# A change to a kernel

A Trainium2 kernel in raw Bass. Each change is traced through the code before it is run; then its result is given, and at the end why.

## The inputs

From the reference program:

~~~python
kernel_name = 'mk_vit_tower_d1_tok_img1024_r4_2a5c5e'
~~~

The reference program's inputs, by name, type and shape:

~~~text
x: float32 [64, 3, 96, 96]
L0_tok_W: float32 [768, 256]
L0_tok_b: float32 [256]
L0_tok_cls_token: float32 [1, 1, 256]
L0_tok_pos_emb: float32 [37, 256]
L0_attn_W0: float32 [256, 256]
L0_attn_Wkv: float32 [512, 256]
L0_attn_bkv: float32 [512]
L0_attn_eta: float32 []
L0_ffn_clip_x: float32 [1]
L0_ffn_clip_down: float32 [1]
L0_ffn_w_gate: float32 [704, 256]
L0_ffn_w_up: float32 [704, 256]
L0_ffn_w_down: float32 [256, 704]
~~~

## The kernel

This version passes the check below. Parts that the changes do not touch are left out, as marked.

~~~python
from contextlib import ExitStack
import numpy as np
import concourse.bass as bass
from concourse import mybir
F32 = mybir.dt.float32
F32R = mybir.dt.float32r
BF16 = mybir.dt.bfloat16
I8 = mybir.dt.int8
ALU = mybir.AluOpType
ACT = mybir.ActivationFunctionType
AX_X = mybir.AxisListType.X
AX_XY = mybir.AxisListType.XY
ABSMAX = bass.bass_isa.ReduceOp.absmax
P = 128
B = 64
D = 256
KD = D // P
FEAT = 16 * 16 * 3
KF = FEAT // P
STEPS = 37
NT = (STEPS - 1) // 2
I = 704
TAIL = I - (I // P) * P
MI = I // P + 1
NGU = 2 * I // P
TOK = 1 + NT * P
NC = 5
TC = TOK // NC
SLOTS = 6
OSLOTS = 3
EPS = 1e-5
QMAX = 127.0
ERR_SCALE = 2.0 / (B * D)
assert TC * NC == TOK and TC <= 512 and 2 * I == NGU * P and TAIL == 64
def build(nc, x, w_tok, cls_rows, pos, w0t, wvt, bias_rows, factor_row, w_gu, w_down, eye, out):
    ctx = ExitStack()
    with ctx:
        def sb(name, shape, dt=F32):
            return ctx.enter_context(nc.sbuf_tensor(name, shape, dt))
        def bank(name, dt=F32, n=512):
            return ctx.enter_context(nc.psum_tensor(name, [P, n], dt))
        def sem(name):
            return ctx.enter_context(nc.semaphore(name))
# ... lines 44 to 48 left out
        ones = sb("ones", [P, P])
        u_sb = sb("u_sb", [P, KD, D])
        wv = sb("wv", [P, KD, D])
        w0 = sb("w0", [P, KD, D])
# ... lines 53 to 118 left out
        od = sb("od", [P, OSLOTS, D])
        p_u = [bank("p_u0"), bank("p_u1")]
        p_tok = bank("p_tok")
        p_r = bank("p_r")
        p_v = bank("p_v")
# ... lines 124 to 130 left out
        g_ps = p_m[0:B, 0:B]
        gu_bank = [(p_u[0], p_u[1]), (p_r, p_v), (p_t, p_m), (p_u[0], p_u[1]), (p_r, p_v), (p_tok, p_tok)]
        dn_bank = [p_t, p_v, p_t2, p_tok, p_r, p_u[0]]
        x_in = [sem("x_in0"), sem("x_in1")]
        wtok_in = [sem("wtok_in0"), sem("wtok_in1")]
        cls_in = sem("cls_in")
        factors_in = sem("factors_in")
        btok_in = sem("btok_in")
        bvb_in = sem("bvb_in")
        ident_in = sem("ident_in")
        identb_ready = sem("identb_ready")
        wtok_hi_ready = sem("wtok_hi_ready")
        wtok_lo_ready = sem("wtok_lo_ready")
        xhi_ready = sem("xhi_ready")
        xlo_ready = sem("xlo_ready")
        xlo1_ready = sem("xlo1_ready")
        pos_rest_in = sem("pos_rest_in")
        wv_in = sem("wv_in")
        pos_in = sem("pos_in")
        pos_head_in = sem("pos_head_in")
        ffn_in = sem("ffn_in")
        sig_done = sem("sig_done")
        consts = sem("consts")
        consts_dve = sem("consts_dve")
        u_ready = sem("u_ready")
        cls_dve = sem("cls_dve")
        cls_pe = sem("cls_pe")
        cls_act = sem("cls_act")
        tok_done = sem("tok_done")
        pos_ready = sem("pos_ready")
        h_ready = sem("h_ready")
        bn1 = sem("bn1")
        mv1_ready = sem("mv1_ready")
        sd1_ready = sem("sd1_ready")
        rs1_ready = sem("rs1_ready")
        xn_ready = sem("xn_ready")
        hb_ready = sem("hb_ready")
        xc_ready = sem("xc_ready")
        t_done = sem("t_done")
        xt_ready = sem("xt_ready")
        xthi_ready = sem("xthi_ready")
        xtlo_ready = sem("xtlo_ready")
        wvhi_ready = sem("wvhi_ready")
        wvlo_ready = sem("wvlo_ready")
        g_done = sem("g_done")
        ms_ready = sem("ms_ready")
        err1_ready = sem("err1_ready")
        mix_done = sem("mix_done")
        v_done = sem("v_done")
        hv_ready = sem("hv_ready")
        r_done = sem("r_done")
        err_ready = sem("err_ready")
        u_done = sem("u_done")
        ua_ready = sem("ua_ready")
        ub_ready = sem("ub_ready")
        h2_ready = sem("h2_ready")
        h2_last = sem("h2_last")
        of_last = sem("of_last")
        bn2 = sem("bn2")
        mv2_ready = sem("mv2_ready")
        sd2_ready = sem("sd2_ready")
        rs2_ready = sem("rs2_ready")
        xn2_ready = sem("xn2_ready")
        amax_ready = sem("amax_ready")
        t2_done = sem("t2_done")
        x2t_ready = sem("x2t_ready")
        wmax_ready = sem("wmax_ready")
        wsc_ready = sem("wsc_ready")
        winv_ready = sem("winv_ready")
        wscale = sem("wscale")
        wdn8_ready = sem("wdn8_ready")
        wdnb_ready = sem("wdnb_ready")
        wdt_done = sem("wdt_done")
        wdt_ready = sem("wdt_ready")
        w8_ready = sem("w8_ready")
        wb_ready = sem("wb_ready")
        wt_done = sem("wt_done")
        wt_ready = sem("wt_ready")
        gmax_dve = sem("gmax_dve")
        gmax_all = sem("gmax_all")
        xq8_ready = sem("xq8_ready")
        xq_ready = sem("xq_ready")
        gate_done = sem("gate_done")
        up_done = sem("up_done")
        sg_ready = sem("sg_ready")
        ht_even = sem("ht_even")
        up_ready = sem("up_ready")
        ht_odd = sem("ht_odd")
        hmax_ready = sem("hmax_ready")
        hq8_ready = sem("hq8_ready")
        hq_ready = sem("hq_ready")
        cq8_ready = sem("cq8_ready")
        cq_ready = sem("cq_ready")
        cdn_done = sem("cdn_done")
        cout_dve = sem("cout_dve")
        dn_done = sem("dn_done")
        od_ready = sem("od_ready")
        of_ready = sem("of_ready")
        out_done = sem("out_done")
        cout_all = sem("cout_all")
        cout_done = sem("cout_done")
        out_t = out.rearrange("b t e -> t b e")
        pos_t = pos[1:STEPS, :].rearrange("(j s) e -> s j e", s=2)
        LOOP = (2, 12)
        HEAD = 3
        GROUP = 4
        NSTORE = NT // GROUP
        NLOOP = (LOOP[1] - LOOP[0]) // 2
        CLS_TILE = LOOP[1]
# ... lines 240 to 243 left out
            def load_x(j, slot):
                sp.dma_start(xp[:, slot], x[j]).then_inc(x_in[slot], 16)
# ... lines 246 to 249 left out
            def load_pos(first, end, signal):
                for s in range(2):
                    sp.dma_start(posb[s * B:(s + 1) * B, first:end, :],
                                 pos_t[s:s + 1, first:end].to_broadcast([B, end - first, D])).then_inc(signal, 16)
# ... lines 254 to 284 left out
                    sp.wait_ge(of_last, 1)
                sp.dma_start(out_t[2 * j + 1:2 * j + 3], h2[:, j, :]).then_inc(out_done, 16)
            sp.wait_ge(cout_done, 16)
            sp.wait_ge(out_done, 16 * (2 * NSTORE + NT - GROUP * NSTORE))
        @block.tensor
        def _(pe):
            def tok(j, s, part):
                if part == 0:
                    if isinstance(j, int) and j == 1:
                        pe.wait_ge(xlo1_ready, 1)
                    else:
                        pe.wait_ge(xlo_ready, j)
                    if not (isinstance(j, int) and j < 1):
                        pe.wait_ge(h_ready, j)
                for k in range(part * KF // 3, (part + 1) * KF // 3):
                    pe.matmul(p_tok[:, 0:D], xp_hi[:, s, k, :], wtok_hi[:, k, :], start=(k == 0), stop=False)
                    pe.matmul(p_tok[:, 0:D], xp_hi[:, s, k, :], wtok_lo[:, k, :], start=False, stop=False)
                    mm = pe.matmul(p_tok[:, 0:D], xp_lo[:, s, k, :], wtok_hi[:, k, :], start=False, stop=(k == KF - 1))
                if part == 2:
                    mm.then_inc(tok_done, 1)
            def transpose1(j, s):
                pe.wait_ge(xn_ready, j + 1)
                for k in range(KD):
                    mm = pe.transpose(t_ps[:, k, :], xn[:, s, k * P:(k + 1) * P], ident[:])
                mm.then_inc(t_done, 1)
            def gram(j, s):
                pe.wait_ge(xt_ready, j + 1)
                if not (isinstance(j, int) and j < 1):
                    pe.wait_ge(ms_ready, j)
                for k in range(KD):
                    mm = pe.matmul(g_ps, xt[:, s, k, 0:B], xt[:, s, k, B:P], start=(k == 0), stop=(k == KD - 1))
                mm.then_inc(g_done, 1)
            def mix(j, s):
                pe.wait_ge(ms_ready, j + 1)
                pe.wait_ge(err1_ready, j + 1)
                pe.matmul(p_r[:, 0:D], ms[:, s, :], err[0:B, s, :], start=False, stop=True,
                          skip_group_check=True).then_inc(mix_done, 1)
            def value(j, s):
                pe.wait_ge(xtlo_ready, j + 1)
                if not (isinstance(j, int) and j < 1):
                    pe.wait_ge(hv_ready, j)
                else:
                    pe.wait_ge(wvlo_ready, 1)
                    pe.wait_ge(cls_dve, 10)
                for k in range(KD):
                    pe.matmul(p_v[:, 0:D], xt_hi[:, s, k, :], wv_hi[:, k, :], start=(k == 0), stop=False)
                    pe.matmul(p_v[:, 0:D], xt_hi[:, s, k, :], wv_lo[:, k, :], start=False, stop=False)
                    mm = pe.matmul(p_v[:, 0:D], xt_lo[:, s, k, :], wv_hi[:, k, :], start=False, stop=(k == KD - 1))
                mm.then_inc(v_done, 1)
            def error(j, s):
                pe.wait_ge(xt_ready, j + 1)
                pe.wait_ge(ua_ready, j + 1)
                pe.wait_ge(ub_ready, j + 1)
                for k in range(KD):
                    mm = pe.matmul(p_r[:, 0:D], xt[:, s, k, :], u_sb[:, k, :], start=(k == 0), stop=(k == KD - 1),
                                   skip_group_check=True)
                mm.then_inc(r_done, 1)
            def update(j, s):
                pe.wait_ge(xc_ready, j + 1)
                pe.wait_ge(err_ready, j + 1)
                for k in range(KD):
                    mm = pe.matmul(p_u[k][:, 0:D], xc[:, s, k * P:(k + 1) * P], err[:, s, :],
                                   start=False, stop=False, skip_group_check=True)
                mm.then_inc(u_done, 1)
            def transpose2(j, s):
                pe.wait_ge(xn2_ready, j + 1)
                if not (isinstance(j, int) and j < 1):
                    pe.wait_ge(x2t_ready, j)
                if isinstance(j, int) and j == CLS_TILE:
                    pe.wait_ge(cls_dve, 15)
                    pe.wait_ge(wt_ready, NGU)
                    for k in range(KD):
                        pe.matmul(c2_ps[:, k:k + 1], c_xn2[:, k * P:(k + 1) * P], ones[0:1, 0:1], start=True, stop=True)
                for k in range(KD):
                    mm = pe.transpose(t2_ps[:, k, :], xn2[:, s, k * P:(k + 1) * P], ident[:])
                mm.then_inc(t2_done, 1)
            def turn_gu(w, s):
                pe.wait_ge(wb_ready, w + 1)
                for k in range(KD):
                    mm = pe.transpose(wt_ps[:, k, :], wgub[:, s, k * P:(k + 1) * P], identb[:])
                mm.then_inc(wt_done, 1)
            def step(j, s):
                static = isinstance(j, int)
                more = not static or j + 2 < NT
                error(j, s)
                if static and j == 0:
                    tok(j + 2, s, 0)
                transpose1(j + 1, 1 - s)
                if more and not (static and j == 0):
                    tok(j + 2, s, 0)
                mix(j, s)
                gram(j + 1, 1 - s)
                if more:
                    tok(j + 2, s, 1)
                    tok(j + 2, s, 2)
                update(j, s)
                value(j, s)
                if not static or j > 0:
                    transpose2(j - 1, 1 - s)
                if not static or 2 <= j < NGU + 2:
                    turn_gu(j - 2, s)
            def keep_clock(n, bank, moving):
                moving = moving.rearrange("p k n -> p (k n)")
                for _ in range(n):
                    pe.matmul(bank[:, 0:moving.shape[1]], ones[:], moving, start=True, stop=True)
            def tok_part(x, w, ks, start=False, stop=False):
                for k in ks:
                    mm = pe.matmul(p_tok[:, 0:D], x[:, 0, k, :], w[:, k, :], start=start and k == ks[0],
                                   stop=stop and k == ks[-1])
                return mm
# ... lines 395 to 410 left out
            for k in range(KD):
                pe.matmul(p_u[k][:, 0:D], ident[:], u_sb[:, k, :], start=True, stop=True, skip_group_check=True)
            pe.wait_ge(cls_dve, 5)
            for k in range(KD):
                mm = pe.matmul(p_t[:, k:k + 1], c_xn[:, k * P:(k + 1) * P], ones[0:1, 0:1], start=True, stop=True)
            mm.then_inc(cls_pe, 1)
            pe.wait_ge(cls_dve, 7)
            for k in range(KD):
                mm = pe.matmul(p_r[0:1, 0:D], cxt[:, k:k + 1], u_sb[:, k, :], start=(k == 0), stop=(k == KD - 1))
            mm.then_inc(cls_pe, 1)
            transpose1(0, 0)
            for k in range(KD):
                mm = pe.matmul(p_v[0:1, 0:D], cxt[:, k:k + 1], wv[:, k, :], start=(k == 0), stop=(k == KD - 1))
            mm.then_inc(cls_pe, 1)
            pe.wait_ge(cls_dve, 9)
            for k in range(KD):
                mm = pe.matmul(p_u[k][:, 0:D], c_xc[:, k * P:(k + 1) * P], c_err,
                               start=False, stop=False, skip_group_check=True)
            mm.then_inc(cls_pe, 1)
            gram(0, 0)
            tok(1, 1, 0)
# ... lines 432 to 436 left out
            with pe.Fori(1, 1 + NLOOP) as n:
                step(2 * n, 0)
                step(2 * n + 1, 1)
            for j in range(LOOP[1], NT - 2):
                step(j, j % 2)
            def turn_down(k, bank):
                pe.wait_ge(wdnb_ready, k + 1)
                dst = bank[:, :].bitcast(BF16)
                for m in range(MI):
                    w = P if m < MI - 1 else TAIL
                    mm = pe.transpose(dst[0:w, m * P:(m + 1) * P], wdnb[:, k, m * P:m * P + w], identb[:])
                mm.then_inc(wdt_done, 1)
            j = NT - 2
            error(j, 0)
            transpose1(j + 1, 1)
            pe.wait_ge(h_ready, NT)
            turn_down(0, p_tok)
            mix(j, 0)
            gram(j + 1, 1)
            value(j, 0)
            update(j, 0)
            value(j + 1, 1)
            transpose2(j - 1, 1)
            error(j + 1, 1)
            turn_down(1, p_t)
            pe.wait_ge(wscale, 5)
            pe.wait_ge(ms_ready, NT)
            pe.matmul(p_m[:, 0:D], ones[:], dscale[:].rearrange("p k n -> p (k n)"),
                      start=True, stop=True).then_inc(wdt_done, 1)
            mix(j + 1, 1)
            transpose2(j, 0)
            pe.wait_ge(wdt_ready, 1)
            keep_clock(1, p_tok, wv)
            transpose2(j + 1, 1)
            keep_clock(2, p_tok, wv)
            def gate_up(c, m, first):
                if not first:
                    left, count = ((up_ready, 3 * c - 1), (ht_even, 3 * c), (ht_even, 3 * c - 1),
                                   (ht_even, 3 * c + 1), (up_ready, 3 * c + 1), (up_ready, 3 * c))[m]
                    pe.wait_ge(left, count)
                parts = ((0, m), (1, MI - 1 + m)) if m < MI - 1 else ((0, NGU - 1),)
                for side, rows in parts:
                    for k in range(KD):
                        mm = pe.matmul(gu_bank[m][side][:, 0:TC], wgut[:, k, rows * P:(rows + 1) * P],
                                       xq[:, k, bass.ts(c, TC)], start=(k == 0), stop=(k == KD - 1))
                    if side == 0:
                        mm.then_inc(gate_done, 1)
                if m < MI - 1:
                    mm.then_inc(up_done, 1)
            pe.wait_ge(wdt_ready, 3)
            pe.wait_ge(x2t_ready, NT)
            pe.wait_ge(ub_ready, NT)
            pe.wait_ge(ua_ready, NT)
            pe.wait_ge(xq_ready, 1)
            for m in range(MI):
                gate_up(0, m, m not in (3, 4))
            with pe.Fori(1, NC) as c:
                pe.wait_ge(xq_ready, c + 1)
                for m in range(MI):
                    gate_up(c, m, False)
            def down(t, s):
                pe.wait_ge(hq_ready, t + 1)
                if not isinstance(t, int):
                    pe.wait_ge(od_ready, t - SLOTS + 1)
                for m in range(MI):
                    w = P if m < MI - 1 else TAIL
                    mm = pe.matmul(dn_bank[s][:, 0:D], hq[0:w, s, m, :], wdnt[0:w, m, :],
                                   start=(m == 0), stop=(m == MI - 1))
                mm.then_inc(dn_done, 1)
            keep_clock(7, p_t2, wv)
            pe.wait_ge(hmax_ready, NC * MI // 2 + 1)
            for t in range(SLOTS):
                down(t, t)
                if t == 2:
                    pe.wait_ge(cq_ready, 1)
                    for m in range(MI):
                        w = P if m < MI - 1 else TAIL
                        mm = pe.matmul(p_m[0:1, 0:D], cq[0:w, m:m + 1], wdnt[0:w, m, :],
                                       start=(m == 0), stop=(m == MI - 1))
                    mm.then_inc(cdn_done, 1)
            with pe.Fori(1, NT // SLOTS) as n:
                for s in range(SLOTS):
                    down(SLOTS * n + s, s)
        @block.scalar
        def _(act):
            def xt_copy(j, s):
                act.wait_ge(t_done, j + 1)
                act.activation(xt[:, s], t_ps, ACT.Copy).then_inc(xt_ready, 1)
                if not (isinstance(j, int) and j < 2):
                    act.wait_ge(v_done, j - 1)
                act.activation(xt_hi[:, s], t_ps, ACT.Copy).then_inc(xthi_ready, 1)
            def std1(j, s):
                act.wait_ge(mv1_ready, j + 1)
                act.activation(sd1[:, s], mv1[:, s, 1:2], ACT.Sqrt, bias=eps[:]).then_inc(sd1_ready, 1)
            def std2(j, s):
                act.wait_ge(mv2_ready, j + 1)
                act.activation(sd2[:, s], mv2[:, s, 1:2], ACT.Sqrt, bias=eps[:]).then_inc(sd2_ready, 1)
            def u_copy(j):
                act.wait_ge(u_done, j + 1)
                act.activation(u_sb[:, 0, :], p_u[0][:, 0:D], ACT.Copy).then_inc(ua_ready, 1)
            def ms_copy(j, s):
                act.wait_ge(g_done, j + 1)
                if not (isinstance(j, int) and j < 2):
                    act.wait_ge(mix_done, j - 1)
                act.activation(ms[:, s, B:P], g_ps, ACT.Identity, scale=negc[0:B, 0:1]).then_inc(ms_ready, 1)
            def x2t_copy(j, s):
                act.wait_ge(t2_done, j + 1)
                if isinstance(j, int) and j == CLS_TILE:
                    act.activation(x2t[:, :, 0], c2_ps, ACT.Copy)
                act.activation(x2t[:, :, bass.ds(j * P + 1, P)], t2_ps, ACT.Copy).then_inc(x2t_ready, 1)
            def x_hi(j, s):
                act.wait_ge(x_in[s], (j // 2 + 1) * 16 if isinstance(j, int) else (j - s) * 8 + 16)
                if not (isinstance(j, int) and j < 2):
                    act.wait_ge(tok_done, j - 1)
                act.activation(xp_hi[:, s], xp[:, s], ACT.Copy).then_inc(xhi_ready, 1)
            def quantise_gu(w, s):
                act.wait_ge(winv_ready, w + 1)
                act.activation(wgu8[:, s, :], wgu[:, w, :], ACT.Identity, scale=winv[:, bass.ds(w, 1)])\
                   .then_inc(w8_ready, 1)
                act.wait_ge(w8_ready, w + 1)
                act.activation(wgub[:, s, :], wgu8[:, s, :], ACT.Copy).then_inc(wb_ready, 1)
            def gu_copy(w):
                act.wait_ge(wt_done, w + 1)
                act.activation(wgut[:, :, bass.ds(w * P, P)], wt_ps, ACT.Copy).then_inc(wt_ready, 1)
            def step(j, s):
                static = isinstance(j, int)
                if not static or j > 1:
                    x2t_copy(j - 2, s)
                if not static or j + 3 < NT:
                    x_hi(j + 3, 1 - s)
                xt_copy(j + 1, 1 - s)
                if not static or 2 <= j < NGU + 2:
                    quantise_gu(j - 2, s)
                ms_copy(j + 1, 1 - s)
                if not static or j > 0:
                    std2(j - 1, 1 - s)
                u_copy(j)
                if not static or j + 2 < NT:
                    std1(j + 2, s)
                if not static or 2 <= j < NGU + 2:
                    gu_copy(j - 2)
            act.dma_start(factors[:], factor_row.to_broadcast([P, 3])).then_inc(factors_in, 16)
            act.dma_start(crow[:, 0:3, :], cls_rows).then_inc(cls_in, 16)
            act.preload_act_table(ACT.Sigmoid)
            x_hi(0, 0)
            half = KF // 2
            for k in range(2):
                act.wait_ge(wtok_in[k], 16)
                act.activation(wtok_hi[:, k * half:(k + 1) * half], wtok[:, k * half:(k + 1) * half], ACT.Copy)\
                   .then_inc(wtok_hi_ready, 1)
            act.wait_ge(factors_in, 16)
            act.activation(sig[:], clipc, ACT.Sigmoid).then_inc(sig_done, 1)
            act.preload_act_table(ACT.Sqrt)
            act.wait_ge(consts_dve, 1)
            act.wait_ge(cls_dve, 3)
            act.activation(cstat[:, 8:9], cstat[:, 7:8], ACT.Sqrt, bias=eps[0:1, :]).then_inc(cls_act, 1)
            act.wait_ge(wv_in, 32)
            act.activation(wv_hi[:], wv[:], ACT.Copy).then_inc(wvhi_ready, 1)
            act.wait_ge(consts, 1)
            act.wait_ge(consts_dve, 2)
            std1(0, 0)
            x_hi(1, 1)
            xt_copy(0, 0)
            act.wait_ge(cls_pe, 4)
            act.activation(u_sb[:, 0, :], p_u[0][:, 0:D], ACT.Copy).then_inc(ua_ready, 1)
            ms_copy(0, 0)
            x_hi(2, 0)
            std1(1, 1)
            step(0, 0)
            step(1, 1)
            with act.Fori(1, 1 + NLOOP) as n:
                step(2 * n, 0)
                step(2 * n + 1, 1)
            def down_copy(k, bank):
                act.wait_ge(wdt_done, 1 + k)
                src = bank[:, :].bitcast(BF16)
                act.activation(wdnt[:, 0:MI - 1, k * P:(k + 1) * P],
                               src[:, 0:(MI - 1) * P].rearrange("p (m n) -> p m n", n=P), ACT.Copy)
                act.activation(wdnt[0:TAIL, MI - 1, k * P:(k + 1) * P], src[0:TAIL, (MI - 1) * P:MI * P],
                               ACT.Copy).then_inc(wdt_ready, 1)
            for j in range(LOOP[1], NT - 2):
                step(j, j % 2)
                if j == LOOP[1]:
                    act.wait_ge(cls_dve, 13)
                    act.activation(cstat[:, 18:19], cstat[:, 17:18], ACT.Sqrt, bias=eps[0:1, :]).then_inc(cls_act, 1)
            x2t_copy(NT - 4, 0)
            xt_copy(NT - 1, 1)
            std2(NT - 3, 1)
            ms_copy(NT - 1, 1)
            down_copy(0, p_tok)
            u_copy(NT - 2)
            x2t_copy(NT - 3, 1)
            std2(NT - 2, 0)
            x2t_copy(NT - 2, 0)
            std2(NT - 1, 1)
            act.preload_act_table(ACT.Silu)
            x2t_copy(NT - 1, 1)
            down_copy(1, p_t)
            act.wait_ge(wdt_done, 3)
            act.activation(drow[:], p_m[:, 0:D], ACT.Copy).then_inc(wdt_ready, 1)
            act.wait_ge(xq8_ready, 1)
            act.activation(xq[:, :, 0:TC], xq8[:, :, 0:TC], ACT.Copy).then_inc(xq_ready, 1)
            def gate(c, m):
                w = P if m < MI - 1 else TAIL
                rows = m if m < MI - 1 else NGU - 1
                act.wait_ge(gate_done, MI * c + m + 1)
                if not isinstance(c, int):
                    act.wait_ge(ht_odd if m % 2 else ht_even, 3 * c + m // 2 - 2)
                act.activation(sg[0:w, m, :], gu_bank[m][0][0:w, 0:TC], ACT.Silu,
                               scale=gsc[0:w, rows:rows + 1]).then_inc(sg_ready, 1)
            def up(c, m):
                w = P if m < MI - 1 else TAIL
                if m < MI - 1:
                    act.wait_ge(up_done, (MI - 1) * c + m + 1)
                    src, scale = gu_bank[m][1][:, 0:TC], gsc[:, MI - 1 + m:MI + m]
                else:
                    src, scale = gu_bank[m][0][TAIL:P, 0:TC], gsc[TAIL:P, NGU - 1:NGU]
                act.activation(up_sb[0:w, m // 2, :], src, ACT.Identity, scale=scale).then_inc(up_ready, 1)
            def gate_up_chunk(c):
                for m in range(MI):
                    gate(c, m)
                    if m % 2:
                        up(c, m)
# ... lines 660 to 663 left out
            def hq_convert(t, s):
                act.wait_ge(hq8_ready, t + 1)
                if not isinstance(t, int):
                    act.wait_ge(dn_done, t - SLOTS + 1)
                act.activation(hq[:, s], hq8[:, s], ACT.Copy).then_inc(hq_ready, 1)
            for t in range(1, SLOTS):
                hq_convert(t, t)
# ... lines 671 to 674 left out
        def _(pool):
            def pos_add(j):
                pool.tensor_tensor(posb[:, j, :], posb[:, j, :], btok, ALU.add).then_inc(pos_ready, 1)
            def hb_add(j, s):
                pool.wait_ge(h_ready, j + 1)
                if not (isinstance(j, int) and j < 2):
                    pool.wait_ge(hv_ready, j - 1)
                pool.tensor_tensor(hb[:, s, :], h[:, s, :], bvb, ALU.add).then_inc(hb_ready, 1)
            def xc_scale(j, s):
                pool.wait_ge(consts_dve, 2)
                pool.wait_ge(xn_ready, j + 1)
                if not (isinstance(j, int) and j < 2):
                    pool.wait_ge(u_done, j - 1)
                pool.tensor_scalar(xc[:, s, :], xn[:, s, :], negc[:, 0:1], 1.0, ALU.mult, ALU.mult).then_inc(xc_ready, 1)
            def x_lo(j, s):
                pool.wait_ge(xhi_ready, j + 1)
                pool.tensor_tensor(xp_lo[:, s], xp[:, s], xp_hi[:, s].bitcast(F32), ALU.subtract)\
                    .then_inc(xlo_ready, 1)
            def h2_add(j, s):
                pool.wait_ge(hv_ready, j + 1)
                pool.wait_ge(err_ready, j + 1)
                pool.tensor_tensor(h2[:, j, :], hv[:, s, :], err[:, s, :], ALU.add).then_inc(h2_ready, 1)
            def down_convert(k):
                pool.wait_ge(wdn8_ready, k + 1)
                pool.tensor_scalar(wdnb[:, k, :], wdn8[:, k, :], 1.0, 1.0, ALU.mult, ALU.mult).then_inc(wdnb_ready, 1)
# ... lines 700 to 741 left out
            def xq_convert(c):
                pool.wait_ge(xq8_ready, c + 1)
                if c == 1:
                    pool.wait_ge(xq_ready, 1)
                pool.tensor_scalar(xq[:, :, bass.ts(c, TC)], xq8[:, :, bass.ts(c, TC)], 1.0, 1.0,
                                   ALU.mult, ALU.mult).then_inc(xq_ready, 1)
            def hidden_odd(c, i):
                w = P if i < MI // 2 - 1 else TAIL
                pool.wait_ge(up_ready, 3 * c + i + 1)
                pool.tensor_tensor(ht[0:w, 2 * i + 1, bass.ts(c, TC)], up_sb[0:w, i, :], sg[0:w, 2 * i + 1, :],
                                   ALU.mult).then_inc(ht_odd, 1)
# ... lines 753 to 762 left out
            def residual(t, s):
                pool.wait_ge(od_ready, t + 1)
                pool.tensor_tensor(h2[:, t, :], od[:, s, :], h2[:, t, :], ALU.add).then_inc(of_ready, 1)
# ... lines 766 to 777 left out
        def _(dve):
            def norm1_stats(j, s):
                dve.wait_ge(tok_done, j + 1)
                dve.wait_ge(pos_ready, j + 1)
                if not (isinstance(j, int) and j < 2):
                    dve.wait_ge(hb_ready, j - 1)
                dve.tensor_tensor(h[:, s, :], p_tok[:, 0:D], posb[:, j, :], ALU.add).then_inc(h_ready, 1)
                dve.wait_ge(h_ready, j + 1)
                dve.bn_stats(st1[:, s, :], h[:, s, :]).then_inc(bn1, 1)
            def norm1_aggr(j, s):
                dve.wait_ge(bn1, 1)
                dve.wait_ge(bn1, j + 1)
                dve.bn_aggr(mv1[:, s, :], st1[:, s, :]).then_inc(mv1_ready, 1)
            def norm1(j, s):
                dve.wait_ge(sd1_ready, j + 1)
                dve.reciprocal(rs1[:, s], sd1[:, s]).then_inc(rs1_ready, 1)
                dve.wait_ge(rs1_ready, j + 1)
                if not (isinstance(j, int) and j < 2):
                    dve.wait_ge(xc_ready, j - 1)
                dve.tensor_scalar(xn[:, s, :], h[:, s, :], mv1[:, s, 0:1], rs1[:, s], ALU.subtract, ALU.mult)\
                   .then_inc(xn_ready, 1)
            def error1(j, s):
                dve.wait_ge(r_done, j + 1)
                if not (isinstance(j, int) and j < 2):
                    dve.wait_ge(h2_ready, j - 1)
                dve.tensor_tensor(err[0:B, s, :], p_r[0:B, 0:D], bvb[0:B, :], ALU.subtract).then_inc(err1_ready, 1)
            def error2(j, s):
                dve.wait_ge(mix_done, j + 1)
                dve.tensor_tensor(err[B:P, s, :], p_r[B:P, 0:D], bvb[B:P, :], ALU.subtract).then_inc(err_ready, 1)
            def value_add(j, s):
                dve.wait_ge(v_done, j + 1)
                dve.wait_ge(hb_ready, j + 1)
                dve.tensor_tensor(hv[:, s, :], p_v[:, 0:D], hb[:, s, :], ALU.add).then_inc(hv_ready, 1)
            def norm2_stats(j, s):
                if isinstance(j, int) and j == NT - 1:
                    dve.wait_ge(h2_last, 1)
                else:
                    dve.wait_ge(h2_ready, j + 1)
                dve.bn_stats(st2[:, s, :], h2[:, j, :]).then_inc(bn2, 1)
                dve.wait_ge(bn2, 1)
                dve.wait_ge(bn2, j + 1)
                dve.bn_aggr(mv2[:, s, :], st2[:, s, :]).then_inc(mv2_ready, 1)
            def norm2(j, s):
                dve.wait_ge(sd2_ready, j + 1)
                dve.reciprocal(rs2[:, s], sd2[:, s]).then_inc(rs2_ready, 1)
                dve.wait_ge(rs2_ready, j + 1)
                if not (isinstance(j, int) and j < 2):
                    dve.wait_ge(t2_done, j - 1)
                dve.tensor_scalar(xn2[:, s, :], h2[:, j, :], mv2[:, s, 0:1], rs2[:, s], ALU.subtract, ALU.mult)\
                   .then_inc(xn2_ready, 1)
            def norm2_max(j, s):
                dve.wait_ge(xn2_ready, j + 1)
                dve.tensor_reduce(amax[:, bass.ds(j, 1)], xn2[:, s, :], AX_X, ALU.max,
                                  apply_absolute_value=True).then_inc(amax_ready, 1)
            def xt_split(j, s):
                dve.wait_ge(xthi_ready, j + 1)
                dve.tensor_tensor(xt_lo[:, s], xt[:, s], xt_hi[:, s].bitcast(F32), ALU.subtract).then_inc(xtlo_ready, 1)
            def u_copy(j):
                dve.wait_ge(u_done, j + 1)
                dve.tensor_copy(u_sb[:, 1, :], p_u[1][:, 0:D]).then_inc(ub_ready, 1)
            def gu_max(w):
                dve.tensor_reduce(wmax[:, bass.ds(w, 1)], wgu[:, w, :], AX_X, ALU.max,
                                  apply_absolute_value=True).then_inc(wmax_ready, 1)
            def gu_scale(w):
                dve.wait_ge(wmax_ready, w + 1)
                dve.tensor_scalar(wsc[:, bass.ds(w, 1)], wmax[:, bass.ds(w, 1)], 1.0 / QMAX, None, ALU.mult)\
                   .then_inc(wsc_ready, 1)
            def gu_inverse(w):
                dve.wait_ge(wsc_ready, w + 1)
                dve.reciprocal(winv[:, bass.ds(w, 1)], wsc[:, bass.ds(w, 1)]).then_inc(winv_ready, 1)
            def step(j, s):
                static = isinstance(j, int)
                weights = not static or 1 <= j < NGU + 1
                more = not static or j + 2 < NT
                error1(j, s)
                if weights:
                    gu_max(j - 1)
                if not static or j > 0:
                    norm2_stats(j - 1, 1 - s)
                error2(j, s)
                if weights:
                    gu_scale(j - 1)
                if not static or j > 0:
                    norm2(j - 1, 1 - s)
                if weights:
                    gu_inverse(j - 1)
                xt_split(j + 1, 1 - s)
                if more:
                    norm1_stats(j + 2, s)
                u_copy(j)
                if more:
                    norm1_aggr(j + 2, s)
                value_add(j, s)
                if more:
                    norm1(j + 2, s)
                if not static or j > 0:
                    norm2_max(j - 1, 1 - s)
            def split_lo(lo, full, hi, ready):
                dve.tensor_tensor(lo, full, hi.bitcast(F32), ALU.subtract).then_inc(ready, 1)
            dve.memset(ht[TAIL:P, MI - 1, :], 0.0)
            dve.memset(eps[:], EPS).then_inc(consts_dve, 1)
            dve.wait_ge(factors_in, 16)
            dve.tensor_scalar(negc[:, 0:1], etac, -ERR_SCALE, None, ALU.mult)
            dve.tensor_scalar(negc[:, 1:2], etac, -ERR_SCALE * B, None, ALU.mult).then_inc(consts_dve, 1)
            dve.wait_ge(cls_in, 16)
            dve.tensor_tensor(c_h, c_in, c_pos, ALU.add).then_inc(cls_dve, 1)
            dve.wait_ge(cls_dve, 1)
            dve.bn_stats(cstat[:, 0:6], c_h).then_inc(cls_dve, 1)
            dve.wait_ge(cls_dve, 2)
            dve.bn_aggr(cstat[:, 6:8], cstat[:, 0:6]).then_inc(cls_dve, 1)
            half = KF // 2
            for k in range(2):
                dve.wait_ge(wtok_hi_ready, k + 1)
                part = slice(k * half, (k + 1) * half)
                split_lo(wtok_lo[:, part], wtok[:, part], wtok_hi[:, part], wtok_lo_ready)
            dve.wait_ge(wv_in, 32)
            dve.tensor_tensor(u_sb[:], w0[:], wv[:], ALU.subtract).then_inc(u_ready, 1)
            dve.wait_ge(consts_dve, 2)
            dve.wait_ge(cls_act, 1)
            dve.reciprocal(cstat[:, 9:10], cstat[:, 8:9]).then_inc(cls_dve, 1)
            dve.wait_ge(cls_dve, 4)
            dve.tensor_scalar(c_xn, c_h, cstat[:, 6:7], cstat[:, 9:10], ALU.subtract, ALU.mult).then_inc(cls_dve, 1)
            norm1_stats(0, 0)
            norm1_aggr(0, 0)
            dve.wait_ge(cls_dve, 5)
            dve.tensor_scalar(c_xc, c_xn, negc[0:1, 1:2], None, ALU.mult).then_inc(cls_dve, 1)
            dve.wait_ge(cls_pe, 1)
            dve.tensor_copy(cxt[:], p_t[:, 0:KD]).then_inc(cls_dve, 1)
            norm1(0, 0)
            dve.tensor_tensor(c_hv, c_h, c_bv, ALU.add).then_inc(cls_dve, 1)
            dve.wait_ge(cls_pe, 2)
            dve.tensor_tensor(c_err, p_r[0:1, 0:D], c_bv, ALU.subtract).then_inc(cls_dve, 1)
            dve.wait_ge(xhi_ready, 2)
            split_lo(xp_lo[:, 1], xp[:, 1], xp_hi[:, 1], xlo1_ready)
            dve.wait_ge(cls_pe, 4)
            dve.tensor_copy(u_sb[:, 1, :], p_u[1][:, 0:D]).then_inc(ub_ready, 1)
            dve.wait_ge(cls_dve, 8)
            dve.tensor_tensor(c_h2, p_v[0:1, 0:D], c_hv, ALU.add).then_inc(cls_dve, 1)
            dve.wait_ge(bvb_in, 16)
            xt_split(0, 0)
            norm1_stats(1, 1)
            norm1_aggr(1, 1)
            dve.wait_ge(cls_dve, 10)
            dve.tensor_tensor(c_out, c_h2, c_err, ALU.add).then_inc(cls_dve, 1)
            norm1(1, 1)
            step(0, 0)
            dve.wait_ge(ident_in, 16)
            dve.tensor_copy(identb[:], ident[:]).then_inc(identb_ready, 1)
            dve.wait_ge(ffn_in, 32)
            step(1, 1)
            with dve.Fori(1, 1 + NLOOP) as n:
                step(2 * n, 0)
                step(2 * n + 1, 1)
            dve.wait_ge(cls_dve, 11)
            dve.bn_stats(cstat[:, 10:16], c_out).then_inc(cls_dve, 1)
            dve.wait_ge(cls_dve, 12)
            dve.bn_aggr(cstat[:, 16:18], cstat[:, 10:16]).then_inc(cls_dve, 1)
            step(LOOP[1], 0)
            dve.wait_ge(cls_act, 2)
            dve.reciprocal(cstat[:, 19:20], cstat[:, 18:19]).then_inc(cls_dve, 1)
            dve.wait_ge(cls_dve, 14)
            dve.tensor_scalar(c_xn2, c_out, cstat[:, 16:17], cstat[:, 19:20], ALU.subtract, ALU.mult).then_inc(cls_dve, 1)
            dve.wait_ge(consts, 1)
            dve.wait_ge(cls_dve, 15)
            dve.tensor_reduce(amax[0:1, NT:NT + 1], c_xn2, AX_X, ALU.max,
                              apply_absolute_value=True).then_inc(cls_dve, 1)
            def down_max(k):
                dve.tensor_reduce(wmax[:, NGU + k:NGU + k + 1], wdn[:, k, :], AX_X, ALU.max,
                                  apply_absolute_value=True).then_inc(wscale, 1)
            def down_quantise(k):
                dve.tensor_scalar(wdn8[:, k, :], wdn[:, k, :], winv[:, NGU + k:NGU + k + 1], None, ALU.mult)\
                   .then_inc(wdn8_ready, 1)
            down_max(0)
            step(LOOP[1] + 1, 1)
            down_max(1)
            step(LOOP[1] + 2, 0)
            dve.wait_ge(wscale, 2)
            dve.tensor_scalar(wsc[:, NGU:], wmax[:, NGU:], 1.0 / QMAX, None, ALU.mult).then_inc(wscale, 1)
            dve.wait_ge(wscale, 3)
            dve.reciprocal(winv[:, NGU:], wsc[:, NGU:]).then_inc(wscale, 1)
            dve.wait_ge(wscale, 4)
            down_quantise(0)
            step(LOOP[1] + 3, 1)
            error1(NT - 2, 0)
            norm2_stats(NT - 3, 1)
            error2(NT - 2, 0)
            xt_split(NT - 1, 1)
            norm2(NT - 3, 1)
            value_add(NT - 2, 0)
            norm2_max(NT - 3, 1)
            u_copy(NT - 2)
            down_quantise(1)
            for k in range(KD):
                last = dve.tensor_scalar(dscale[:, k, :], ident[:], wsc[:, NGU + k:NGU + k + 1], None, ALU.mult)
            last.then_inc(wscale, 1)
            value_add(NT - 1, 1)
            norm2_stats(NT - 2, 0)
            error1(NT - 1, 1)
            error2(NT - 1, 1)
            dve.wait_ge(err_ready, NT)
            dve.wait_ge(hv_ready, NT)
            dve.tensor_tensor(h2[:, NT - 1, :], hv[:, 1, :], err[:, 1, :], ALU.add).then_inc(h2_last, 1)
            norm2(NT - 2, 0)
            norm2_stats(NT - 1, 1)
            norm2_max(NT - 2, 0)
            norm2(NT - 1, 1)
            norm2_max(NT - 1, 1)
            dve.wait_ge(amax_ready, NT)
            dve.wait_ge(cls_dve, 16)
            dve.tensor_reduce(gmax[:, 0:1], amax[:], AX_X, ALU.max).then_inc(gmax_dve, 1)
            dve.wait_ge(gmax_all, 1)
            dve.wait_ge(sig_done, 1)
            dve.tensor_scalar(gmax[:, 1:2], gall[:, 0:1], sig[:, 0:1], 1.0 / QMAX, ALU.mult, ALU.mult)\
               .then_inc(gmax_dve, 1)
            dve.wait_ge(gmax_dve, 2)
            dve.reciprocal(gmax[:, 2:3], gmax[:, 1:2]).then_inc(gmax_dve, 1)
            dve.wait_ge(gmax_dve, 3)
            dve.wait_ge(x2t_ready, NT)
            for c in range(NC):
                dve.tensor_scalar(xq8[:, :, bass.ts(c, TC)], x2t[:, :, bass.ts(c, TC)], gmax[:, 2:3], None,
                                  ALU.mult).then_inc(xq8_ready, 1)
                if c == 0:
                    dve.tensor_scalar(gsc[:], wsc[:, 0:NGU], gmax[:, 1:2], None, ALU.mult).then_inc(gmax_dve, 1)
            def hidden_even(c, m):
                dve.wait_ge(sg_ready, MI * c + m + 1)
                dve.wait_ge(up_done, (MI - 1) * c + m + 1)
                dve.scalar_tensor_tensor(ht[:, m, bass.ts(c, TC)], gu_bank[m][1][:, 0:TC], gsc[:, MI - 1 + m:MI + m],
                                         sg[:, m, :], ALU.mult, ALU.mult).then_inc(ht_even, 1)
            def hidden_max(c, i):
                dve.wait_ge(ht_even, 3 * c + i + 1)
                dve.wait_ge(ht_odd, 3 * c + i + 1)
                dve.tensor_reduce(hmax[:, bass.ds(c, 1), i], ht[:, 2 * i:2 * i + 2, bass.ts(c, TC)], AX_XY, ALU.max,
                                  apply_absolute_value=True).then_inc(hmax_ready, 1)
            dve.wait_ge(gmax_dve, 4)
            hidden_even(0, 0)
            hidden_even(0, 2)
            hidden_max(0, 0)
            hidden_even(0, 4)
            hidden_max(0, 1)
            with dve.Fori(1, NC) as c:
                hidden_even(c, 0)
                hidden_max(c - 1, 2)
# ... lines 1020 to 1038 left out
            def hq_round(t, s):
                if not isinstance(t, int):
                    dve.wait_ge(hq_ready, t - SLOTS + 1)
                dve.tensor_scalar(hq8[:, s], ht[:, :, bass.ds(t * P + 1, P)], gmax[:, 6:7], None,
                                  ALU.mult).then_inc(hq8_ready, 1)
            def down_scale(t, s):
                if not isinstance(t, int) or t >= OSLOTS:
                    dve.wait_ge(of_ready, t - OSLOTS + 1)
                dve.wait_ge(dn_done, t + 1)
                dve.scalar_tensor_tensor(od[:, s % OSLOTS, :], dn_bank[s][:, 0:D], gmax[:, 5:6], drow[:],
                                         ALU.mult, ALU.mult).then_inc(od_ready, 1)
            LAG = 3
# ... lines 1051 to 1076 left out
def kernel(**inputs):
# ... lines 1078 to 1082 left out
    def chunks(w):
        return w.reshape(-1, P, w.shape[1]).transpose(1, 0, 2)
# ... lines 1085 to 1101 left out
    aps = {name: nc.dram_tensor(name, v.shape, mybir.dt.from_np(v.dtype), kind="ExternalInput").ap()
           for name, v in arrays.items()}
    aps["out"] = nc.dram_tensor("out", (B, STEPS, D), F32, kind="ExternalOutput").ap()
# ... lines 1105 to 1108 left out
~~~

## The check

Each version is built for the chip and then run in the instruction-level simulator with its race detector on. The run must end, and the outputs must be finite and agree with the reference within bounds. A version can fail by a data race, a semaphore race, a deadlock, NaN or inf, wrong values, a read of memory that it has not written, or a refusal by the build. The simulator fills memory that was never written with NaN and refuses most reads of bytes that still belong to an earlier tile.

## Change 1, to the kernel above

~~~diff
--- before.py
+++ after.py
@@ -181,8 +181,7 @@
         r_done = sem("r_done")
         err_ready = sem("err_ready")
         u_done = sem("u_done")
-        ua_ready = sem("ua_ready")
-        ub_ready = sem("ub_ready")
+        us_ready = sem("us_ready")
         h2_ready = sem("h2_ready")
         h2_last = sem("h2_last")
         of_last = sem("of_last")
@@ -333,8 +332,7 @@
                 mm.then_inc(v_done, 1)
             def error(j, s):
                 pe.wait_ge(xt_ready, j + 1)
-                pe.wait_ge(ua_ready, j + 1)
-                pe.wait_ge(ub_ready, j + 1)
+                pe.wait_ge(us_ready, j + 1)
                 for k in range(KD):
                     mm = pe.matmul(p_r[:, 0:D], xt[:, s, k, :], u_sb[:, k, :], start=(k == 0), stop=(k == KD - 1),
                                    skip_group_check=True)
@@ -485,8 +483,7 @@
                     mm.then_inc(up_done, 1)
             pe.wait_ge(wdt_ready, 3)
             pe.wait_ge(x2t_ready, NT)
-            pe.wait_ge(ub_ready, NT)
-            pe.wait_ge(ua_ready, NT)
+            pe.wait_ge(us_ready, NT)
             pe.wait_ge(xq_ready, 1)
             for m in range(MI):
                 gate_up(0, m, m not in (3, 4))
@@ -531,9 +528,12 @@
             def std2(j, s):
                 act.wait_ge(mv2_ready, j + 1)
                 act.activation(sd2[:, s], mv2[:, s, 1:2], ACT.Sqrt, bias=eps[:]).then_inc(sd2_ready, 1)
+            def u_read():
+                act.activation(u_sb[:, 0, :], p_u[0][:, 0:D], ACT.Copy)
+                act.activation(u_sb[:, 1, :], p_u[1][:, 0:D], ACT.Copy).then_inc(us_ready, 1)
             def u_copy(j):
                 act.wait_ge(u_done, j + 1)
-                act.activation(u_sb[:, 0, :], p_u[0][:, 0:D], ACT.Copy).then_inc(ua_ready, 1)
+                u_read()
             def ms_copy(j, s):
                 act.wait_ge(g_done, j + 1)
                 if not (isinstance(j, int) and j < 2):
@@ -598,7 +598,7 @@
             x_hi(1, 1)
             xt_copy(0, 0)
             act.wait_ge(cls_pe, 4)
-            act.activation(u_sb[:, 0, :], p_u[0][:, 0:D], ACT.Copy).then_inc(ua_ready, 1)
+            u_read()
             ms_copy(0, 0)
             x_hi(2, 0)
             std1(1, 1)
@@ -832,9 +832,6 @@
             def xt_split(j, s):
                 dve.wait_ge(xthi_ready, j + 1)
                 dve.tensor_tensor(xt_lo[:, s], xt[:, s], xt_hi[:, s].bitcast(F32), ALU.subtract).then_inc(xtlo_ready, 1)
-            def u_copy(j):
-                dve.wait_ge(u_done, j + 1)
-                dve.tensor_copy(u_sb[:, 1, :], p_u[1][:, 0:D]).then_inc(ub_ready, 1)
             def gu_max(w):
                 dve.tensor_reduce(wmax[:, bass.ds(w, 1)], wgu[:, w, :], AX_X, ALU.max,
                                   apply_absolute_value=True).then_inc(wmax_ready, 1)
@@ -864,7 +861,6 @@
                 xt_split(j + 1, 1 - s)
                 if more:
                     norm1_stats(j + 2, s)
-                u_copy(j)
                 if more:
                     norm1_aggr(j + 2, s)
                 value_add(j, s)
@@ -909,8 +905,6 @@
             dve.tensor_tensor(c_err, p_r[0:1, 0:D], c_bv, ALU.subtract).then_inc(cls_dve, 1)
             dve.wait_ge(xhi_ready, 2)
             split_lo(xp_lo[:, 1], xp[:, 1], xp_hi[:, 1], xlo1_ready)
-            dve.wait_ge(cls_pe, 4)
-            dve.tensor_copy(u_sb[:, 1, :], p_u[1][:, 0:D]).then_inc(ub_ready, 1)
             dve.wait_ge(cls_dve, 8)
             dve.tensor_tensor(c_h2, p_v[0:1, 0:D], c_hv, ALU.add).then_inc(cls_dve, 1)
             dve.wait_ge(bvb_in, 16)
@@ -965,7 +959,6 @@
             norm2(NT - 3, 1)
             value_add(NT - 2, 0)
             norm2_max(NT - 3, 1)
-            u_copy(NT - 2)
             down_quantise(1)
             for k in range(KD):
                 last = dve.tensor_scalar(dscale[:, k, :], ident[:], wsc[:, NGU + k:NGU + k + 1], None, ALU.mult)
~~~

### Trace

1. The diff in its order.
 - Semaphores: `ua_ready` and `ub_ready` become one, `us_ready`.
 - PE `error`: two waits become `pe.wait_ge(us_ready, j + 1)`, guarding `u_sb`.
 - PE before gate/up: two waits at NT become `pe.wait_ge(us_ready, NT)`, guarding banks `p_u[0]` and `p_u[1]`.
 - ACT: new `u_read` copies both banks into `u_sb[:, 0]` and `u_sb[:, 1]`, with one increment on the second copy. `u_copy` calls it after `u_done`.
 - ACT prologue: `u_read()` after `act.wait_ge(cls_pe, 4)`.
 - DVE: `u_copy` and its `u_done` wait are removed, along with its calls in `step` and in the tail.
 - DVE prologue: `dve.wait_ge(cls_pe, 4)` and the copy of `p_u[1]` are removed.

2. Counts of `us_ready`. The prologue gives 1. `step(0)` and `step(1)` give 3. NLOOP = (12 - 2) // 2 = 5, so the loop covers j = 2..11 and reaches 13. Static steps 12..15 reach 17, and `u_copy(NT - 2)` with NT = 18 reaches 18. `error(0)` needs 1, `error(7)` needs 8, `error(17)` needs 18, and the gate/up wait needs 18. The counts close.

3. Does the single increment cover both ACT copies? Only the second carries `.then_inc(us_ready, 1)`. The Trainium skill's PSUM page says the ScalarE queue is strict FIFO and that engine-attached updates fire on instruction completion. The two copies write disjoint halves of `u_sb` and neither reads the other's output. The increment on the later copy therefore stands for both.

4. Is the new ACT operand legal, and is the old data free? `p_u[1][:, 0:D]` is fp32 PSUM and the output is fp32 SBUF, as for `p_u[0]`. The earlier content of `u_sb[:, 1]` was written by DVE at `u_ready` and read by the PE seeding matmuls and the `p_r[0:1]` product. ACT waits for `cls_pe` 4, which the `c_xc` matmul raises after all of these, so those readers are finished. In a middle trip, j = 7, `error(7)` reads `u_sb`, `update(7)` raises `u_done` to 8, and ACT overwrites only after `act.wait_ge(u_done, 8)`. `update(8)` comes after `error(8)`, which waits for `us_ready` 9, so the bank reads are finished before PE writes again. This closes in both directions.

5. Could the combined semaphore deadlock? In ACT `step(j)`, `u_copy(j)` stands where it stood, with the same wait on `u_done`. The second copy depends on the same PE update. No new wait is introduced, so no cycle is added.

6. Did the removed steady-state wait `dve.wait_ge(u_done, j + 1)` protect other DVE work?
 - After it came `norm1_aggr(j + 2)`, which touches `st1` and `mv1`. The previous ACT read of `mv1[:, s]` ended before `sd1_ready`, which `norm1(j)` already waited on.
 - `value_add(j, s)` has its own `dve.wait_ge(v_done, j + 1)`, and in `step` PE issues `value` after `update`.
 - `norm1(j + 2, s)` overwrites `xn[:, s]`. Its reader `transpose1(j)` precedes `error(j)` on PE, whose `r_done` was awaited in `error1(j)`. The Pool reader is covered by `dve.wait_ge(xc_ready, j - 1)`, called with j + 2, so it needs j + 1.
 - `error1(j + 1)` writes `err[:, 1 - s]`, last read on PE by `update(j - 1)`, which precedes the `error(j + 1)` behind `r_done` j + 2.
 Nothing in the loop relied on the removed wait.

7. Tail. After the removed `u_copy(NT - 2)` come `down_quantise(1)` and the `dscale` writes, which touch weights only. `value_add(NT - 1, 1)` waits for `v_done` 18, and PE issues `update(16)` before `value(17)`. The tail closes.

8. Prologue: what else stood behind the removed `dve.wait_ge(cls_pe, 4)`? PE raises `cls_pe` to 1 for the transposed `c_xn` in `p_t`, 2 for `p_r[0:1]`, 3 for `p_v[0:1, 0:D]` (`cxt` times `wv`), and 4 for the `p_u` update. After the removed lines DVE runs `dve.wait_ge(cls_dve, 8)` and then `dve.tensor_tensor(c_h2, p_v[0:1, 0:D], c_hv, ALU.add)`. That instruction reads the PE output belonging to `cls_pe` 3. The highest `cls_pe` wait left on DVE before it is 2, ahead of `c_err`.

9. Does another remaining wait imply `cls_pe` 3?
 - `cls_dve` 8 counts DVE increments only: 1 `c_h`, 2 stats, 3 aggr, 4 reciprocal, 5 `c_xn`, 6 `c_xc`, 7 `cxt`, 8 `c_hv`. It says nothing of PE.
 - `dve.wait_ge(xhi_ready, 2)` comes from ACT `x_hi(1, 1)`, issued before `xt_copy(0, 0)` and before `act.wait_ge(cls_pe, 4)`. The earlier ACT waits printed there are for inputs, constants, `cls_dve` 3 and `mv1_ready` 1. None comes from the `p_v` product.
 - `xthi_ready`, awaited in `xt_split(0, 0)`, comes after the `c_h2` add.
 - On PE, between `cls_pe` 2 and 3 stand `transpose1(0, 0)` and the two `p_v` matmuls. DVE can leave its wait for 2 while these are still outstanding.

10. Is the reverse direction guarded? PE's next wait is `pe.wait_ge(cls_dve, 9)`, after the `p_v` matmuls, so it does not order them before DVE's read. `value(0, 0)` waits for `cls_dve` 10, which protects only the later overwrite. DVE's write of `c_h2` is therefore unordered with the matmuls that fill `p_v[0:1]`. The Trainium skill's overview names unsynchronised access to the same memory a real hazard, and a hardware error on PSUM.

11. Would timing hide it? DVE first runs `c_err` and `split_lo` over 6 * 128 = 768 fp32 elements, which may well outlast the short PE work, so the values may come out right. That is elapsed time, not an ordering, and the race detector looks for an ordering. Omitted lines in the PE block before seeding and in Pool do not add a DVE wait between the printed adjacent lines.

12. Weighing. The merged `us_ready` count, both `u_sb` directions and the steady loop close. The removed prologue wait also carried the only PE-to-DVE edge for the class token's `p_v` result. The forecast is a race report on `p_v` between the PE matmul and the DVE `c_h2` add. A read of bytes of `p_v` not yet written is possible only on an unlucky schedule, so it ranks below it.

Verdict before the run: it fails with a data race (chance of passing: 4 in 100).

### Result

The version failed with a data race.

~~~text
PsumBankConflict: PSUM bank conflict (core 0): DVE READ(p_v) and the earlier PE WRITE(p_v) both use PSUM bank 4, partitions 0-31, and nothing orders them: the earlier instruction is PE instruction #41 and engine DVE is only synchronized with PE instructions through #37.
Prior Instruction I-202 :  PE Matmult out=[dt.float32@p_v_set:[[512, 1], [1, 256]]] in=[dt.float32@wv_set+256:[[512, 128], [1, 256]], dt.float32@cxt_set+1:[[2, 128], [1, 1]]] start_tensor_calc=False stop_tensor_calc=True tile_size=(128, 32) tile_position=(0, 0)  update:S[cls_pe]++1
Current Instruction I-1726 : DVE TensorTensor wait:S[cls_dve]>=8 out=[dt.float32@crow_set+2048:[[2816, 1], [1, 256]]] in=[dt.float32@p_v_set:[[512, 1], [1, 256]], dt.float32@crow_set+1792:[[2816, 1], [1, 256]]] op=AluOpType.add  update:S[cls_dve]++1
~~~

## Trying a fix

Steps 8 to 10 found it. PE #41, the matmul on `p_v` carrying `cls_pe`, makes that count 3; DVE's add waits only for `cls_dve` 8 and knows PE through #37. A repair must supply `cls_pe` 3 before `c_h2`; 4 would also await the unrelated `p_u` update.

~~~diff
--- before.py
+++ after.py
@@ -906,4 +906,5 @@
             dve.wait_ge(xhi_ready, 2)
             split_lo(xp_lo[:, 1], xp[:, 1], xp_hi[:, 1], xlo1_ready)
+            dve.wait_ge(cls_pe, 3)
             dve.wait_ge(cls_dve, 8)
             dve.tensor_tensor(c_h2, p_v[0:1, 0:D], c_hv, ALU.add).then_inc(cls_dve, 1)
~~~

The wait orders the add after both `p_v` matmuls. It cannot deadlock: PE reaches `cls_pe` 3 with `cls_dve` 7 and `xn_ready` 1, which DVE raises earlier. Later PSUM reads have their own waits, and ACT's copies wait for `cls_pe` 4 or `u_done`. A second fault hidden behind the old wait for 4, perhaps through storage declared in left-out lines, is the remaining risk, and a small one. Chance of passing: 93 in 100.

The patched version passed the check.

The pass confirms that one wait for `cls_pe` 3 suffices for this check; the patched version was not run on a chip. It cures the fault, since DVE now waits for the completed `p_v` product. It does not await the `p_u` update that `cls_pe` 4 marks, and the merged `us_ready` and ACT's two copies stay. The storage risk that the forecast hung on left-out lines did not show.

## Why change 1 failed

The deciding rule is that accesses by two engines to one PSUM bank and quadrant need an ordering, as the Trainium skill's PSUM page states. By that page, an overlap on a chip raises `PSUM_COLLISION` and colliding reads mostly return wrong data; a merely early read would take stale data. Before the change, `dve.wait_ge(cls_pe, 4)` ahead of DVE's `p_u[1]` copy also protected the add.

The trace in hindsight. Step 8 decided the case, by asking what else the removed `dve.wait_ge(cls_pe, 4)` ordered, and steps 9 and 10 closed the alternatives. The result settles the doubt of step 11: the checker objects although DVE may be late in practice. The patched version keeps the merged `us_ready` and passes, which supports steps 2 to 7 in the simulator. Step 11 touched on left-out lines, but the verdict did not rest on them.

To carry over. When a copy is moved to another engine and its wait is deleted with it, check every later instruction on the old engine that reads what the producer wrote, or writes over what the producer read or wrote, and name the remaining wait that orders it after that work.
